# A change to a kernel

A Trainium2 kernel in raw Bass for eight cores. Each change is traced through the code before it is run; then its result is given, and at the end why.

## The inputs

The reference program's inputs, by name, type and shape, before any split over the cores:

~~~text
x: float32 [8, 224, 512]
ctx_1024: float32 [8, 750, 512]
L0_attn_Wq: float32 [512, 512]
L0_attn_Wkv_short: float32 [512, 1024]
L0_attn_Wkv_long: float32 [512, 1024]
L0_attn_Wo: float32 [512, 512]
L0_attn_mix_weight: float32 []
L0_attn_decay_factor: float32 []
L0_xattn_Wq: float32 [512, 512]
L0_xattn_Wkv: float32 [1024, 512]
L0_xattn_Wo: float32 [512, 512]
L0_ffn_router_w: float32 [512, 4]
L0_ffn_router_b: float32 [4]
L0_ffn_wq: float32 [4, 512, 512]
L0_ffn_bq: float32 [4, 512]
L0_ffn_wk: float32 [4, 512, 512]
L0_ffn_bk: float32 [4, 512]
L0_ffn_wv: float32 [4, 512, 512]
L0_ffn_bv: float32 [4, 512]
L0_ffn_wo: float32 [4, 512, 512]
L0_ffn_bo: float32 [4, 512]
~~~

## The kernel

This version passes the check below. Parts that the changes do not touch are left out, as marked.

~~~python
from contextlib import ExitStack
import concourse.bass as bass
from concourse import mybir
ALU = mybir.AluOpType
ACT = mybir.ActivationFunctionType
AX = mybir.AxisListType
F32 = mybir.dt.float32
F32R = mybir.dt.float32r
CORES, L, D, H, E, C = 8, 224, 512, 16, 4, 750
HD = D // H
T = L // 2
QT = L // T
KC = D // 128
M = KC
# ... lines 15 to 41 left out
def wait_read(eng, ring, job):
    eng.wait_ge(ring.freed(job), ring.at[job] // NA + 1)
# ... lines 44 to 73 left out
    for job in jobs:
# ... lines 75 to 77 left out
        for j, job in enumerate(jobs):
# ... lines 79 to 91 left out
def pe_channels(pe, ring, job, j, w, xnt, tiles=range(2)):
# ... lines 93 to 115 left out
    job = (p * R + r) * (M // 2) + j
# ... lines 117 to 162 left out
def pe_output(pe, ring, job, q, w, o):
    take_bank(pe, ring, job)
    pe_products(pe, ring.bank(job)[0:T, :],
                [([part[:, r, q * T:(q + 1) * T] for part in o], [part[:, r, :] for part in w])
                 for r in range(R)]).then_inc(ring.ready, 1)
# ... lines 168 to 183 left out
def dve_norm_rows(dve, normed, chain, c, q):
    veps, root, inv, rstd = (t[:, q:q + 1] for t in (c.veps, c.root, c.inv, c.rstd))
    c.normalised += 1
    chain.link(dve.bn_stats(c.stats[:, q, :], c.x_sb[:, q, :]))
    chain.link(dve.bn_aggr(c.mean_var[:, q, :], c.stats[:, q, :]))
    dve.tensor_scalar(veps, c.mean_var[:, q, 1:2], EPS, None, ALU.add).then_inc(c.root_in, 1)
    dve.wait_ge(c.root_out, c.normalised)
    chain.link(dve.reciprocal(inv, root))
    chain.link(dve.tensor_tensor(rstd, inv, inv, ALU.mult))
    chain.link(dve.tensor_tensor(rstd, rstd, veps, ALU.mult))
    chain.link(dve.tensor_scalar(rstd, rstd, -0.5, 1.5, ALU.mult, ALU.add))
    chain.link(dve.tensor_tensor(rstd, rstd, inv, ALU.mult))
    dve.tensor_scalar(c.xn[:, q, :], c.x_sb[:, q, :], c.mean_var[:, q, 0:1], rstd, ALU.subtract, ALU.mult
                      ).then_inc(normed, 1)
def dve_maxima(dve, g, st, n, p, r, j, neg_max):
    job = (p * R + r) * (M // 2) + j
# ... lines 200 to 207 left out
def dve_residual(dve, normed, chain, ring, stage, c):
    for q in range(QT):
        job = f"{stage}.out{q}"
        wait_done(dve, ring, job)
        dve.tensor_tensor(c.x_sb[:, q, :], c.x_sb[:, q, :], ring.bank(job)[0:T, :], ALU.add
# ... lines 213 to 215 left out
def dve_norm_groups(dve, g, chain, pv, recip, weighted, o_sb, factors, ahead_of):
    o_chain = Chain(dve, g.o_ready)
    for p in range(g.passes):
        for r in range(R):
# ... lines 220 to 225 left out
            dve.scalar_tensor_tensor(out=weighted[:] if p else o, in0=recip[:], scalar=factors[p],
                                     in1=bank[:, 0:L], op0=ALU.mult, op1=ALU.mult).then_inc(g.pv_free, 1)
            dve.wait_ge(g.pv_free, 3 + group)
            if p:
                o_chain.link(dve.tensor_tensor(o, o, weighted[:], ALU.add))
def dve_norm_split(dve, g, n, chain, o_chain, pv, recip, weighted, o_split, ahead_of):
    for r in range(R):
# ... lines 233 to 236 left out
        for span in spans:
            high, low = o_split[:, 0, r, span], o_split[:, 1, r, span]
            chain.link(dve.reciprocal(recip[:, span], bank[:, L:2 * L][:, span]))
            dve.tensor_tensor(high, recip[:, span], bank[:, span], ALU.mult)
            product = dve.tensor_tensor(weighted[:, span], recip[:, span], bank[:, span], ALU.mult)
# ... lines 242 to 246 left out
            o_chain.link(dve.tensor_tensor(low, weighted[:, span], high.bitcast(F32), ALU.subtract))
# ... lines 248 to 253 left out
def load_stack(eng, ready, r, stack, high, low, high_blocks, low_block):
    src = slice(HD * r, HD * (r + 1))
    for block in high_blocks:
        eng.dma_start(stack[HD * block:HD * (block + 1), r, :, :].bitcast(F32), high[src, :, :].bitcast(F32)
                      ).then_inc(ready, DMA)
    eng.dma_start(stack[HD * low_block:HD * (low_block + 1), r, :, :].bitcast(F32), low[src, :, :].bitcast(F32)
# ... lines 260 to 271 left out
class Common:
    def __init__(self, nc, ctx):
        def sb(name, shape, dt=F32):
            return ctx.enter_context(nc.sbuf_tensor(name, shape, dt))
# ... lines 276 to 279 left out
        self.x_sb = sb("x_sb", [T, QT, D])
# ... lines 281 to 289 left out
        self.router_w, self.router_bias = sb("router_w", [128, KC, E]), sb("router_bias", [T, E])
# ... lines 291 to 295 left out
        self.value_bias = sb("value_bias", [128, E, M])
# ... lines 297 to 301 left out
def attentions(nc, c, x_in, a_weights, mix, decay, dist_in, ident_in, ctx_in, x_weights, cos_in, sin_in, rot_in,
               e_weights, router_w, router_b, value_bias):
    with ExitStack() as ctx:
        def sb(name, shape, dt=F32, scope=ctx):
            return scope.enter_context(nc.sbuf_tensor(name, shape, dt))
# ... lines 307 to 314 left out
        at_join, at_norm = ["x.v0"], ["x.v1"]
        queries_x = ["x.q0", "x.q1"]
        at_stack, along_x = ["x.v2", "x.v3"], ["x.v4", "x.v5"]
        order = (["a.xnt0", "a.xnt1"] + split_a + values_a + along_scores + at_turn
                 + [job for jobs in along_tiles.values() for job in jobs] + at_join + ["a.out0", "a.out1"] + at_norm
                 + ["x.xnt0", "x.xnt1"] + queries_x + ["x.rq0", "x.rq1"] + at_stack
                 + along_x[:1] + ["x.max0"] + along_x[1:] + [f"x.max{r}" for r in range(1, R)] + ["x.out0", "x.out1"])
        turned = [job for job in order if job[:3] in ("x.r",) or job[2] == "r"]
        context_keys, turned_queries = ([job for job in turned if job[3] == what] for what in "kq")
        ring = BankRing(c.bank, order, new_sem, "ax")
# ... lines 325 to 371 left out
        with ExitStack() as early_scope:
            w_halves = [[sb(f"a_w_{half}{i}", [128, KC, D], F32R, early_scope) for half in ("high", "low")]
                        for i in range(2)]
            xnt_parts = [sb(f"a_xnt_{half}", [128, KC, L], F32R, early_scope) for half in ("high", "low")]
# ... lines 376 to 378 left out
        with ExitStack() as self_scope:
            w_values = {name: sb(f"a_w_{name}", [128, KC, D], F32, self_scope) for name in ("vs", "vl")}
            high = {name: sb(f"a_{name}_high", [128, M, L], F32R, self_scope) for name in names_a}
            low = {name: sb(f"a_{name}_low", [128, M, L], F32R, self_scope) for name in names_a}
# ... lines 383 to 422 left out
        x_order = [("job", k) for k in range(group_jobs + 2)] + [("turn", 0)]
        x_order += [("job", k) for k in range(group_jobs + 2, 2 * group_jobs)]
        first_mixed, mixed_tiles = 2 * group_jobs, (R - 2) * group_tiles
        for i in range(R * group_tiles):
            x_order.append(("tile", i))
            left = jobs_x - first_mixed
            jobs = [("job", first_mixed + k) for k in range(i * left // mixed_tiles, (i + 1) * left // mixed_tiles)
                    if i < mixed_tiles]
            pair = [("pair", i // 2 - 2)] * (i >= 4 and i % 2 == 0)
            x_order += jobs[:-1] + pair + [("values", i - 1)] * (i > 0) + jobs[-1:]
            r, t = divmod(i, group_tiles)
            if r < R - 1 and t == (0 if r == 0 else 1):
                x_order.append(("turn", r + 1))
        x_order += [("pair", R * group_tiles // 2 - 2), ("values", R * group_tiles - 1)]
# ... lines 437 to 442 left out
        with nc.Block() as block:
            @block.sync
            def _(sp):
                def load(to, source, sem):
                    sp.dma_start(to, source).then_inc(sem, DMA)
                for q in range(QT):
                    load(c.x_sb[:, q, :], x_in[q], x_loaded[q])
# ... lines 450 to 468 left out
                for r in range(R):
                    load_stack(sp, a.stack_ready[r], r, q_stack, high["q"], low["q"], *Q_BLOCKS)
                    load_stack(sp, a.stack_ready[r], r, k_stacks[0], high["ks"], low["ks"], *K_BLOCKS)
# ... lines 472 to 501 left out
            def _(pool):
# ... lines 503 to 508 left out
                for r in range(R):
                    load_stack(pool, long_ready[r], r, k_stacks[1], high["kl"], low["kl"], *K_BLOCKS)
                pool.wait_ge(tables_loaded, 3 * DMA)
                def cosines(job):
                    raw, _, cos_j, _, _ = rotated(job)
                    wait_done(pool, ring, job)
                    pool.tensor_tensor(raw, raw, cos_j, ALU.mult).then_inc(cos_ready, 1)
# ... lines 516 to 533 left out
                for k in range(x_pairs):
# ... lines 535 to 537 left out
                    pool.tensor_tensor(pair_space[k % len(pair_space)][0:CK], p_x[2 * k % x.slots][0:CK],
                                       p_x[(2 * k + 1) % x.slots][0:CK], ALU.add).then_inc(pair_added, 1)
            @block.scalar
            def _(act):
                act.sem_inc(a.exp_done, NST)
                def evacuate(job):
# ... lines 544 to 549 left out
                    if stage == "a" and what in names_a:
                        if what == "ks":
                            act.wait_ge(bias_ready, 1)
                        act.activation(high[what][:, 2 * j:2 * j + 2, :].rearrange("p c n -> p (c n)"),
# ... lines 554 to 629 left out
            def _(dve):
                chain = Chain(dve, a.dve_chain)
                dve.sem_inc(a.pv_free, 1)
                def sin_half(job):
# ... lines 634 to 638 left out
                    dve.tensor_tensor(blocks(sin_part[:, j % 2, 0:size], job), blocks(ring.bank(job)[:, 0:size], job),
                                      sin_j, ALU.mult).then_inc(ring.freed(job), 1)
                def rotate(job):
# ... lines 642 to 645 left out
                    dve.tensor_tensor(raw, raw, blocks(sin_part[:, j % 2, 0:size], job), ALU.add).then_inc(summed, 1)
# ... lines 647 to 655 left out
                chain.link(dve.tensor_scalar(slope[:], knobs[:, 1:2], -1.0, 1.0, ALU.mult, ALU.add))
                chain.link(dve.tensor_scalar(slope[:], slope[:], -1.0 / a.scale, None, ALU.mult))
                chain.link(dve.tensor_copy(slope_high[:], slope[:]))
                chain.link(dve.tensor_scalar(is_flat[:], slope[:], 0.0, None, ALU.is_equal))
                dve.tensor_tensor(key_scale[:], slope_high[:].bitcast(F32), is_flat[:], ALU.add)
                chain.link(dve.tensor_tensor(slope[:], slope[:], is_flat[:], ALU.add))
                chain.link(dve.reciprocal(exp_scale[:], slope[:]))
                chain.link(dve.tensor_tensor(exp_scale[:], exp_scale[:], key_scale[:], ALU.mult))
                chain.link(dve.tensor_copy(key_scale[:], exp_scale[:]))
                chain.link(dve.reciprocal(exp_scale[:], key_scale[:]))
                dve.tensor_scalar(exp_scale[:], exp_scale[:], a.scale, None, ALU.mult).then_inc(bias_ready, 1)
# ... lines 667 to 669 left out
                dve.tensor_scalar(diagonal[:], c.ident[0:T, 0:T], slope_high[0:T, 0:1].bitcast(F32), None, ALU.mult
# ... lines 671 to 682 left out
                for i, job in enumerate(split_a):
                    name, part = job[2:-1], slice(2 * int(job[-1]), 2 * int(job[-1]) + 2)
                    dve.wait_ge(a.high_ready, i + 1)
                    dve.scalar_tensor_tensor(
                        out=low[name][:, part, :].rearrange("p c n -> p (c n)"), in0=ring.bank(job)[:, 0:2 * L],
                        scalar=key_scale[:, 0:1] if name == "ks" else 1.0,
                        in1=high[name][:, part, :].rearrange("p c n -> p (c n)").bitcast(F32),
                        op0=ALU.mult, op1=ALU.subtract).then_inc(ring.freed(job), 1)
# ... lines 691 to 700 left out
                chain.link(dve.tensor_scalar(alpha[:, 0:1], alpha[:, 0:1], 1.0, None, ALU.add))
                chain.link(dve.reciprocal(alpha[:, 0:1], alpha[:, 0:1]))
                chain.link(dve.tensor_scalar(alpha[:, 1:2], alpha[:, 0:1], -1.0, 1.0, ALU.mult, ALU.add))
# ... lines 704 to 736 left out
                def divide(group):
                    dve.wait_ge(x.o_ready, len(halves) * (group + 1))
                    dve.tensor_tensor(o_sb[:, group, :], recip[:], c.pv[group % NPV][:, 0:L], ALU.mult
                                      ).then_inc(x.pv_free, 1)
                halves = [slice(q * T, (q + 1) * T) for q in range(QT)]
                for what, i in x_order:
# ... lines 743 to 748 left out
                    elif what == "turn":
# ... lines 750 to 758 left out
                for q, half in enumerate(halves):
                    invert(R - 1, half)
                    dve.wait_ge(x.o_ready, len(halves) * (R - 1) + (q + 1))
                    dve.tensor_tensor(o_sb[:, R - 1, half], recip[:, half], c.pv[(R - 1) % NPV][:, half], ALU.mult
# ... lines 763 to 765 left out
            def _(pe):
# ... lines 767 to 774 left out
                def step(job, k):
                    j, bank = int(job[-1]), ring.bank(job)
                    if k == 0:
# ... lines 778 to 780 left out
                        if job == "x.v0":
# ... lines 782 to 786 left out
                    if job[2] == "r" and job[3] == "q":
# ... lines 788 to 790 left out
                        last = True
                    elif job[2] == "r":
                        mm = pe.matmul(bank[:, 0:HALF], rot[:], k_raw[:, j // 2, (j % 2) * HALF:(j % 2 + 1) * HALF],
                                       start=True, stop=True)
                        last = True
                    elif job[2] == "k":
                        m, part = j // 2, slice((j % 2) * HALF, (j % 2 + 1) * HALF)
                        m, part = j // 2, slice((j % 2) * (C - CHUNK), (j % 2) * (C - CHUNK) + CHUNK)
                        last = k == KC - 1
                        mm = context_products(bank[:, 0:CHUNK], k, *[
                            [half[:, k, m * 128:(m + 1) * 128] for half in (x_high["k"], x_low["k"])],
                            [half[:, k, part] for half in (ctx_high, ctx_low)]])
                    else:
                        last = k == KC - 1
                        mm = context_products(bank[0:CK, :], k, *[
                            [half[:, k, j * CK:(j + 1) * CK] for half in (ctx_high, ctx_low)],
                            [half[:, k, :] for half in (x_high["v"], x_low["v"])]])
                    if last:
# ... lines 809 to 848 left out
                for q in range(QT):
                    pe_output(pe, ring, f"a.out{q}", q, [a_w["out"]], [o_sb])
# ... lines 851 to 870 left out
                def turn(r):
                    pe.wait_ge(x.score_read, (r + 1) * group_jobs)
                    take_bank(pe, ring, f"x.max{r}")
                    for q in range(QT):
                        mm = pe.transpose(ring.bank(f"x.max{r}")[0:M, q * T:(q + 1) * T],
                                          c.neg_max[:, 0, q, M * r:M * (r + 1)], c.ident[0:T, 0:T])
                    mm.then_inc(ring.ready, 1)
                def score_tile(i):
                    r, t = divmod(i, group_tiles)
                    if t == 0:
                        pe.wait_ge(x.max_in_stack, DMA * (r + 1))
                    if i == 0:
                        pe.wait_ge(x.score_read, first_mixed - 1)
                    elif i <= mixed_tiles:
                        pe.wait_ge(x.exp_done, i)
                    elif i == mixed_tiles + 1:
                        pe.wait_ge(x.score_read, jobs_x)
                    else:
                        pe.wait_ge(x.exp_done, i - 1)
                    for m in range(M):
                        mm = pe.matmul(c.st[tile_slot(i)][0:CK, m // 2, (m % 2) * L:(m % 2 + 1) * L],
                                       k_stack[0:x.rows[0], r, m, t * CK:(t + 1) * CK], q_stack[0:x.rows[0], r, m, :],
                                       start=True, stop=True)
                    mm.then_inc(x.st_ready, 1)
                def value_tile(i):
                    r, t = divmod(i, group_tiles)
                    pe.wait_ge(x.exp_done, i + 1)
                    if t == 0 and r >= NPV:
                        pe.wait_ge(x.pv_free, r - 1)
                    pe_value_products(pe, x, c.pv[r % NPV], r, t, c.ones, v, p_x[i % x.slots], i // 2 >= x_pairs)
                def sum_pair(k):
                    pe.wait_ge(pair_added, k + 1)
                    r, t = divmod(2 * k + 1, group_tiles)
                    for m in range(M):
                        mm = pe.matmul(c.pv[r % NPV][HD * m:HD * (m + 1), L:2 * L], c.ones[0:CK, :],
                                       pair_space[k % len(pair_space)][0:CK, m, :], start=False,
                                       stop=(t == group_tiles - 1), skip_group_check=True)
                    mm.then_inc(pair_summed, 1)
                pe.wait_ge(x_rows_set, DMA)
                for what, i in x_order:
                    if what == "job":
                        score_job(i)
                    elif what == "turn":
                        turn(i)
                    elif what == "tile":
                        score_tile(i)
                    elif what == "pair":
                        sum_pair(i)
                    else:
                        value_tile(i)
                pe.wait_ge(x_w_loaded["out"], DMA)
                pe.wait_ge(x.pv_free, R - 1)
                for q in range(QT):
                    pe.wait_ge(last_divided, q + 1)
                    pe_output(pe, ring, f"x.out{q}", q, [x_w["out"]], [o_sb])
                for q in range(QT):
                    pe.wait_ge(c.normed, q + 1)
                    for k in range(KC):
                        pe.transpose(c.st[0][:, k // 2, (k % 2) * L + q * T:(k % 2) * L + (q + 1) * T],
                                     c.xn[:, q, k * 128:(k + 1) * 128], c.ident[0:T, 0:T])
def load_expert_weight(eng, c, weights, j):
    e, i = WEIGHT_ORDER[j]
    slot = j % RAWS
    to, sem = c.w[:, RAW_SLOTS[slot], :, :], c.raw_loaded[slot]
    if i != OUT_WEIGHT:
        eng.dma_start(to, weights[i][e, :, :, :]).then_inc(sem, DMA)
        return
    for r in range(R):
        eng.dma_start(to[HD * r:HD * (r + 1), :, :],
                      weights[i][e, :, r, :].rearrange("(m d) n -> d m n", m=M)).then_inc(sem, DMA)
def experts(nc, c, weights, bq_in, bk_in, bo_in, out):
    with ExitStack() as ctx:
        def sb(name, shape, dt=F32):
            return ctx.enter_context(nc.sbuf_tensor(f"e_{name}", shape, dt))
        def new_sem(name):
            return ctx.enter_context(nc.semaphore(f"e_{name}"))
        last = E - 1
        pairs = M // 2
        turns = QT * pairs
        slots = 3
        scale = 0.5
# ... lines 952 to 961 stand in the diff
            order += [job for jobs in beside_scores[e] + beside_tiles[e] for job in jobs]
        order += [f"{last}.out0", f"{last}.out1"]
        ring = BankRing(c.bank, order, new_sem, "ring")
        loaded, raw_ready = new_sem("biases_loaded"), new_sem("raw_ready")
        split_high, split = new_sem("split_high"), new_sem("split")
        logits_ready, logits_read = new_sem("logits_ready"), new_sem("logits_read")
        shifted_ready, probs_ready = new_sem("shifted_ready"), new_sem("probs_ready")
        constants_set, picks_set = new_sem("constants_set"), new_sem("picks_set")
        mask_ready, diagonal_ready, gate_ready = new_sem("mask_ready"), new_sem("diagonal_ready"), new_sem("gate_ready")
        mask_spread, mask_copied = new_sem("mask_spread"), new_sem("mask_copied")
        w_rounded, w_ready = new_sem("w_rounded"), new_sem("w_ready")
        qk_ready, bo_added, stored = new_sem("qk_ready"), new_sem("bo_added"), new_sem("stored")
        score_ready, score_read = new_sem("score_ready"), new_sem("score_read")
        max_turned, max_copied = new_sem("max_turned"), new_sem("max_copied")
        st_ready, exp_done, p_used = new_sem("st_ready"), new_sem("exp_done"), new_sem("p_used")
        o_ready, last_divided, last_ready = new_sem("o_ready"), new_sem("last_divided"), new_sem("last_ready")
        chained = new_sem("dve_chain")
        w_high, w_low = (sb(f"w_{half}", [128, 4, KC, D], F32R) for half in ("high", "low"))
        xnt = sb("xnt", [128, 2, KC, L], F32R)
        raw = sb("raw", [128, KC, L])
# ... lines 982 to 988 stand in the diff
        bias = {"q": sb("bq", [128, E, M]), "k": sb("bk", [128, E, M])}
        bv, bo = c.value_bias, sb("bo", [T, E, D])
        shifted, probs, gate, mask = (sb(name, [T, E, QT]) for name in ("shifted", "probs", "gate", "mask"))
        logits = sb("logits", [T, E, QT])
        top, above = (sb(name, [T, QT]) for name in ("top", "above"))
        def scratch(i, columns=E * QT):
            return c.st[1][0:T, 0, i * E * QT:i * E * QT + columns]
        logits_too, rank, spread_mask = (scratch(i).rearrange("p (e t) -> p e t", e=E) for i in range(3))
        total = scratch(3, QT)
        one = sb("one", [T, 128])
        ones_row, diagonals = sb("ones_row", [T, 128], F32R), sb("diagonals", [T, E, QT, T], F32R)
        mask_row = sb("mask_row", [128, E, L], F32R)
        pick32, picks = sb("pick32", [128, HD]), sb("picks", [128, M, T], F32R)
        def halves_of_banks(ap):
            return ap.rearrange("p (a b) n -> p a (b n)", a=2)
        def per_token(ap):
            return ap.rearrange("p e t -> p t e")
        def over_tokens(ap):
            return ap.unsqueeze(1).broadcast_to([T, E, QT])
        def rows_of(r):
            return slice(HD * r, HD * (r + 1))
        o_last = raw
        last_parts = [(m, slice(0, L)) for m in range(M - 1)] + [(M - 1, slice(q * T, (q + 1) * T)) for q in range(QT)]
        with nc.Block() as block:
            @block.sync
            def _(sp):
                sp.dma_start(bias["q"][:], bq_in).then_inc(loaded, DMA)
                sp.dma_start(bias["k"][:], bk_in).then_inc(loaded, DMA)
                sp.dma_start(bo[:], bo_in.partition_broadcast(T)).then_inc(loaded, DMA)
                for j in range(RAWS_EARLY, len(WEIGHT_ORDER)):
                    if j >= RAWS:
                        sp.wait_ge(w_ready, j - RAWS + 1)
                    load_expert_weight(sp, c, weights, j)
                for q in range(QT):
                    wait_read(sp, ring, f"{last}.out{q}")
                    sp.dma_start(out[q], c.x_sb[:, q, :]).then_inc(stored, DMA)
                sp.wait_ge(stored, QT * DMA)
            @block.gpsimd
            def _(pool):
                pool.memset(neg_max[:], 0.0).then_inc(constants_set, 1)
                pool.memset(one[:], 1.0).then_inc(constants_set, 1)
                for j, (e, i) in enumerate(WEIGHT_ORDER[:-1]):
                    pool.wait_ge(w_rounded, j + 1)
                    pool.tensor_tensor(w_low[:, i], c.w[:, RAW_SLOTS[j % RAWS], :, :], w_high[:, i].bitcast(F32),
                                       ALU.subtract).then_inc(w_ready, 1)
            @block.scalar
            def _(act):
                def round_weight(e, i):
                    j = WEIGHT_ORDER.index((e, i))
                    if e > 0:
                        wait_done(act, ring, f"{e - 1}." + ("q1", "k1", "v1", "out1")[i])
                    act.wait_ge(c.raw_loaded[j % RAWS], raw_landed(j))
                    act.copy(w_high[:, i], c.w[:, RAW_SLOTS[j % RAWS], :, :]).then_inc(w_rounded, 1)
                def channels(job):
                    e, name, j = int(job[0]), job[2], int(job[3])
                    wait_done(act, ring, job)
                    for a in range(2):
                        m = 2 * j + a
                        ins = act.activation(qk[name][:, e % 2, m, :], ring.bank(job)[:, a * L:(a + 1) * L],
                                             ACT.Identity, bias=bias[name][:, e, m:m + 1])
                        if a == 0:
                            ins.then_inc(qk_ready, 1)
                    ins.then_inc(ring.freed(job), 1)
                def values(e, q):
                    job = f"{e}.v{q}"
                    wait_done(act, ring, job)
                    act.copy(v[:, e % 2, q, :], ring.bank(job)[0:T, :]).then_inc(ring.freed(job), 1)
                def add_value_bias(k):
                    m, span = last_parts[k]
                    act.wait_ge(last_divided, k + 1)
                    act.activation(o_last[:, m, span], o_last[:, m, span], ACT.Identity, bias=bv[:, last, m:m + 1]
                                   ).then_inc(last_ready, 1)
                def exps(e, i):
                    n = turns * e + i
                    act.wait_ge(st_ready, n + 1)
                    if n >= slots:
                        act.wait_ge(p_used, 2 * (n - slots + 1))
                    act.activation(p_sb[0:T, n % slots].rearrange("p r a n -> p r (a n)"), c.st_all[0:T, :, 0:2 * L],
                                   ACT.Exp, bias=mask[:, e, i % QT:i % QT + 1], scale=scale).then_inc(exp_done, 1)
                round_weight(0, 0)
                st = c.st[0][:, :, 0:2 * L]
                act.copy(halves_of_banks(raw[:]), st).then_inc(raw_ready, 1)
                act.copy(halves_of_banks(xnt[:, 0, :, :]), st).then_inc(split_high, 1)
                round_weight(0, 1)
                act.wait_ge(shifted_ready, 1)
                act.activation(probs[:], shifted[:], ACT.Exp).then_inc(probs_ready, 1)
                round_weight(0, 2)
                act.wait_ge(loaded, 3 * DMA)
                act.wait_ge(c.value_bias_loaded, DMA)
                channels("0.q0")
                channels("0.q1")
                round_weight(1, 0)
                channels("0.k0")
                channels("0.k1")
                round_weight(1, 1)
                for i in range(2):
# ... lines 1085 to 1095 stand in the diff
                    for j in range(turns):
                        for job in beside_scores[e][j]:
                            if job[2] in "qk":
                                channels(job)
                            elif job[2] == "v":
                                values(e, int(job[3]))
# ... lines 1102 to 1115 stand in the diff
            def _(dve):
                chain, o_chain = Chain(dve, chained), Chain(dve, o_ready)
                chain.link(dve.tensor_reduce(pick32[:], c.ident[:].rearrange("p (r d) -> p d r", r=R), AX.X, ALU.add))
                dve.tensor_copy(picks[:], pick32[:, 0:M].unsqueeze(2).broadcast_to([128, M, T])).then_inc(picks_set, 1)
                dve.wait_ge(split_high, 1)
                dve.tensor_tensor(halves_of_banks(xnt[:, 1, :, :]), c.st[0][:, :, 0:2 * L],
                                  halves_of_banks(xnt[:, 0, :, :]).bitcast(F32), ALU.subtract).then_inc(split, 1)
                dve.wait_ge(constants_set, 2)
                dve.tensor_copy(ones_row[:], one[:]).then_inc(picks_set, 1)
                dve.wait_ge(c.router_loaded, 2 * DMA)
                dve.wait_ge(logits_ready, 1)
                for q in range(QT):
                    ins = dve.tensor_tensor(logits[:, :, q:q + 1], c.pv[1][0:T, q * E:(q + 1) * E].unsqueeze(2),
                                            c.router_bias[:].unsqueeze(2), ALU.add)
                ins.then_inc(logits_read, 1)
                dve.wait_ge(logits_read, 1)
                dve.tensor_copy(logits_too, logits[:])
                chain.link(dve.tensor_reduce(top[:], per_token(logits[:]), AX.X, ALU.max))
                dve.tensor_tensor(shifted[:], logits_too, over_tokens(top[:]), ALU.subtract).then_inc(shifted_ready, 1)
                for e in range(E):
                    ins = dve.memset(rank[:, e, :], float(E - 1 - e))
                chain.link(ins)
                for i in range(E):
                    for j in range(i + 1, E):
                        chain.link(dve.tensor_tensor(above[:], logits[:, i, :], logits_too[:, j, :], ALU.is_ge))
                        dve.tensor_tensor(rank[:, j, :], rank[:, j, :], above[:], ALU.add)
                        chain.link(dve.tensor_tensor(rank[:, i, :], rank[:, i, :], above[:], ALU.subtract))
                chain.link(dve.tensor_scalar(rank, rank, 2.0, None, ALU.is_lt))
                chain.link(dve.tensor_scalar(spread_mask, rank, MASKED, -MASKED, ALU.mult, ALU.add))
                dve.tensor_tensor(diagonals[:].rearrange("p e q n -> p (e q) n"),
                                  c.ident[0:T, 0:T].unsqueeze(1).broadcast_to([T, E * QT, T]),
                                  scratch(2).unsqueeze(2).broadcast_to([T, E * QT, T]),
                                  ALU.mult).then_inc(diagonal_ready, 1)
                dve.tensor_copy(mask[:], spread_mask).then_inc(mask_ready, 1)
                dve.wait_ge(probs_ready, 1)
                chain.link(dve.tensor_reduce(total, per_token(probs[:]), AX.X, ALU.add))
                chain.link(dve.reciprocal(total, total))
                chain.link(dve.tensor_tensor(probs[:], probs[:], over_tokens(total), ALU.mult))
                dve.tensor_tensor(gate[:], probs[:], rank, ALU.mult).then_inc(gate_ready, 1)
                dve.wait_ge(gate_ready, 1)
                dve.wait_ge(loaded, 3 * DMA)
                dve.wait_ge(c.value_bias_loaded, DMA)
                def maxima(e, j):
                    pair, q = divmod(j, QT)
                    dve.wait_ge(score_ready, turns * e + j + 1)
                    dve.tensor_reduce(neg_max[:, q, :, 2 * pair:2 * pair + 2],
                                      c.st_all[0:T, :, 0:2 * L].rearrange("p r (a n) -> p r a n", a=2),
                                      AX.X, ALU.max, negate=True).then_inc(score_read, 1)
# ... lines 1164 to 1187 stand in the diff
                    chain.link(dve.tensor_tensor(bank[:, 0:L], recip[:], bank[:, 0:L], ALU.mult))
                    chain.link(dve.tensor_scalar(high, bank[:, 0:L], bv[:, e, m:m + 1], None, ALU.add))
                    o_chain.link(dve.scalar_tensor_tensor(out=low, in0=bank[:, 0:L], scalar=bv[:, e, m:m + 1],
                                                          in1=high.bitcast(F32), op0=ALU.add, op1=ALU.subtract))
                def divide_last(k):
                    m, span = last_parts[k]
                    bank = c.pv[m % NPV]
                    pair, a = divmod(m, 2)
                    dve.wait_ge(p_used, 2 * (turns * last + QT * (pair + 1) - 1) + a + 1)
                    chain.link(dve.reciprocal(recip[:, span], bank[:, L:2 * L][:, span]))
                    dve.tensor_tensor(o_last[:, m, span], recip[:, span], bank[:, span], ALU.mult
                                      ).then_inc(last_divided, 1)
                    dve.wait_ge(last_divided, k + 1)
                for e in range(E):
# ... lines 1202 to 1223 stand in the diff
                    add_output(last, q)
            @block.tensor
# ... lines 1226 to 1232 stand in the diff
                    pe.wait_ge(w_ready, WEIGHT_ORDER.index((e, i)) + 1)
                def do(job):
                    e, what, j = int(job[0]), job[2:-1], int(job[-1])
                    wait_weight(e, ["q", "k", "v", "out"].index(what))
                    if what == "v":
# ... lines 1238 to 1244 stand in the diff
                    pair, q = divmod(j, QT)
                    n = turns * e + j
                    if j == 0:
                        pe.wait_ge(gate_ready, 1)
                        pe.wait_ge(qk_ready, len(early) * (e + 1))
                        for job in early[1::2]:
                            wait_read(pe, ring, f"{e}.{job}")
                        if e:
                            pe.wait_ge(exp_done, n)
                    else:
                        pe.wait_ge(score_read, n)
                    for a in range(2):
                        m = 2 * pair + a
                        for r in range(R):
                            pe.matmul(c.st_all[0:T, r, a * L:(a + 1) * L],
                                      qk["q"][rows_of(r), e % 2, m, q * T:(q + 1) * T],
                                      qk["k"][rows_of(r), e % 2, m, :], start=True, stop=False)
                        for r in range(R):
                            mm = pe.matmul(c.st_all[0:T, r, a * L:(a + 1) * L], picks[rows_of(r), 0, :],
                                           mask_row[rows_of(r), e, :], start=False, stop=True)
                    mm.then_inc(score_ready, 1)
                def turn(e, pair):
                    pe.wait_ge(score_read, turns * e + QT * (pair + 1))
                    if pair:
                        pe.wait_ge(max_copied, pairs * e + pair)
                    elif e:
                        pe.wait_ge(o_ready, M * e - 1)
                    for q in range(QT):
                        mm = pe.transpose(c.pv[0][:, q * T:(q + 1) * T], neg_max[:, q].rearrange("p r d -> p (r d)"),
                                          c.ident[0:T, 0:T])
                    mm.then_inc(max_turned, 1)
                def score_tile(e, i):
                    pair, t = divmod(i, QT)
                    n = turns * e + i
                    if i == 0:
                        pe.wait_ge(max_copied, pairs * e + 1)
                        pe.wait_ge(score_read, turns * (e + 1))
                    else:
                        pe.wait_ge(exp_done, n)
                    if t == 0 and pair:
                        pe.wait_ge(max_copied, pairs * (e + 1))
                    for a in range(2):
                        m = 2 * pair + a
                        for r in range(R):
                            pe.matmul(c.st_all[0:T, r, a * L:(a + 1) * L],
                                      qk["k"][rows_of(r), e % 2, m, t * T:(t + 1) * T],
                                      qk["q"][rows_of(r), e % 2, m, :], start=True, stop=False)
                        for r in range(R):
                            mm = pe.matmul(c.st_all[0:T, r, a * L:(a + 1) * L], picks[rows_of(r), m, :],
                                           max_row[rows_of(r), pair, :], start=False, stop=True)
                    mm.then_inc(st_ready, 1)
                def value_tile(e, i):
                    pair, t = divmod(i, QT)
                    n = turns * e + i
                    if i == 0:
                        pe.wait_ge(max_copied, pairs * (e + 1))
                        for q in range(QT):
                            wait_read(pe, ring, f"{e}.v{q}")
                    pe.wait_ge(exp_done, n + 1)
                    for a in range(2):
                        m = 2 * pair + a
                        g = M * e + m
                        if t == 0 and e == last and pair:
                            pe.wait_ge(last_divided, m - NPV + 1)
                        elif t == 0 and g >= NPV:
                            pe.wait_ge(o_ready, g - NPV + 1)
                        for sums in range(2):
                            for r in range(R):
                                head = R * m + r
                                left = c.ones[0:T, :] if sums else v[:, e % 2, t, head * HD:(head + 1) * HD]
                                mm = pe.matmul(c.pv[m % NPV][rows_of(r), sums * L:(sums + 1) * L], left,
                                               p_sb[0:T, n % slots, r, a, :], start=(t == 0 and not sums),
                                               stop=(t == QT - 1), skip_group_check=True)
                        mm.then_inc(p_used, 1)
                pe.wait_ge(c.router_loaded, 2 * DMA)
                pe.wait_ge(raw_ready, 1)
                for q in range(QT):
                    mm = pe_products(pe, c.pv[1][0:T, q * E:(q + 1) * E],
                                     [([raw[:, k, q * T:(q + 1) * T]], [c.router_w[:, k, :]]) for k in range(KC)])
                mm.then_inc(logits_ready, 1)
# ... lines 1325 to 1333 left out
                do("0.v0")
                do("0.v1")
                pe.wait_ge(mask_copied, 2)
                def last_output(k):
                    m, span = last_parts[k]
                    pe.wait_ge(last_ready, k + 1)
                    for q in range(span.start // T, span.stop // T):
                        job = f"{last}.out{q}"
# ... lines 1342 to 1347 left out
                for e in range(E):
                    for j in range(turns):
                        if j == QT:
                            turn(e, 0)
                        scores(e, j)
                        if j == 0 and e:
                            value_tile(e - 1, turns - 1)
                        for job in beside_scores[e][j]:
                            do(job)
                    for i in range(turns):
                        score_tile(e, i)
                        if i == 0:
                            turn(e, 1)
                        for job in beside_tiles[e][i]:
# ... lines 1362 to 1367 left out
                value_tile(last, turns - 1)
                for k in range(2, len(last_parts)):
                    last_output(k)
def decoder_layer(nc, x, ctx_t, a_weights, mix, decay, dist, ident, x_weights, cos, sin, rot, router_w, router_b,
                  e_weights, bq, bk, bv, bo, out):
    with ExitStack() as ctx:
# ... lines 1374 to 1376 left out
        experts(nc, c, e_weights, bq, bk, bo, out)
def kernel(**inputs):
# ... lines 1379 to 1408 left out
    e_weights.append(shared("e_w_out", head_rows(get("L0_ffn_wo"))))
# ... lines 1410 to 1419 left out
    args = [
# ... lines 1421 to 1434 left out
        shared("bq", get("L0_ffn_bq").reshape(E, M, 128).transpose(2, 0, 1)),
        shared("bk", get("L0_ffn_bk").reshape(E, M, 128).transpose(2, 0, 1)),
        shared("bv", get("L0_ffn_bv")),
        shared("bo", get("L0_ffn_bo")),
# ... lines 1439 to 1443 left out
~~~

## The check

Each version is built for the chip and then run in the instruction-level simulator with its race detector on. The run must end, and the outputs must be finite and agree with the reference within bounds. A version can fail by a data race, a semaphore race, a deadlock, NaN or inf, wrong values, a read of memory that it has not written, or a refusal by the build. The simulator fills memory that was never written with NaN and refuses most reads of bytes that still belong to an earlier tile.

## Change 1, to the kernel above

~~~diff
--- before.py
+++ after.py
@@ -952,10 +952,10 @@
         early = ["q0", "q1", "k0", "k1"]
         beside_scores = [[[f"{e + 1}.{job}"] for job in early] for e in range(last)]
         beside_scores.append([[], [f"{last}.v0"], [f"{last}.v1"], [f"{last - 1}.out0"]])
-        beside_tiles = [[["1.v0"], ["1.v1"], [], []]]
+        beside_tiles = [[["1.v0"], [], [], ["1.v1"]]]
         for e in range(1, last - 1):
             beside_tiles.append([[f"{e - 1}.out0"], [f"{e - 1}.out1"], [f"{e + 1}.v0"], [f"{e + 1}.v1"]])
-        beside_tiles.append([[f"{last - 2}.out0"], [f"{last - 2}.out1"], [], []])
+        beside_tiles.append([[f"{last - 2}.out0"], [], [], [f"{last - 2}.out1"]])
         beside_tiles.append([[f"{last - 1}.out1"], [], [], []])
         order = [f"0.{job}" for job in early + ["v0", "v1"]]
         for e in range(E):
@@ -982,7 +982,7 @@
         qk = {name: sb(name, [128, 2, M, L]) for name in "qk"}
         v = sb("v", [T, 2, QT, D])
         p_sb = sb("p", [128, slots, R, 2, L])
-        o_split = sb("o_split", [128, 2, M, L], F32R)
+        o_split = sb("o_split", [128, 2, 2, M, L], F32R)
         recip = sb("recip", [128, L])
         neg_max = sb("neg_max", [T, QT, R, HD])
         max_row = sb("max_row", [128, pairs, L], F32R)
@@ -1085,11 +1085,11 @@
                     act.wait_ge(mask_spread, i + 1)
                     act.copy(mask_row[:, 2 * i:2 * i + 2, :].rearrange("p e n -> p (e n)"), c.pv[i][:, 0:2 * L]
                              ).then_inc(mask_copied, 1)
+                for q in range(QT):
+                    values(0, q)
                 round_weight(1, 2)
                 round_weight(0, 3)
                 act.wait_ge(mask_ready, 1)
-                for q in range(QT):
-                    values(0, q)
                 for e in range(E):
                     if 0 < e < last:
                         round_weight(e + 1, 2)
@@ -1102,14 +1102,13 @@
                         if j % QT == 1 and e + 2 < E:
                             round_weight(e + 2, j // QT)
                     for i in range(turns):
-                        if i == QT and e == 0:
-                            values(1, 0)
+                        if (e, i) in ((0, 1), (1, turns - 1)):
+                            values(e + 1, 0)
                         exps(e, i)
                         if i == QT - 1 and 0 < e < last:
                             round_weight(e, 3)
                         if i == turns - 1 and e < last - 1:
-                            for q in range(0 if e else 1, QT):
-                                values(e + 1, q)
+                            values(e + 1, 1)
                 for k in range(len(last_parts)):
                     add_value_bias(k)
             @block.vector
@@ -1164,24 +1163,25 @@
                 def max_rows(e, pair):
                     dve.wait_ge(max_turned, pairs * e + pair + 1)
                     dve.tensor_copy(max_row[:, pair, :], c.pv[0][:, 0:L]).then_inc(max_copied, 1)
-                def add_output_bias(e):
-                    for q in range(QT):
-                        if e:
-                            dve.wait_ge(bo_added, QT * (e - 1) + (q + 1))
-                        dve.scalar_tensor_tensor(out=c.x_sb[:, q, :], in0=bo[:, e, :], scalar=gate[:, e, q:q + 1],
-                                                 in1=c.x_sb[:, q, :], op0=ALU.mult, op1=ALU.add).then_inc(bo_added, 1)
+                def add_output_bias(e, q):
+                    if e:
+                        dve.wait_ge(bo_added, QT * (e - 1) + (q + 1))
+                    if e >= 3:
+                        wait_read(dve, ring, f"{e - 3}.out{q}")
+                    dve.scalar_tensor_tensor(out=c.x_sb[:, q, :], in0=bo[:, e, :], scalar=gate[:, e, q:q + 1],
+                                             in1=c.x_sb[:, q, :], op0=ALU.mult, op1=ALU.add).then_inc(bo_added, 1)
                 def add_output(e, q):
                     job = f"{e}.out{q}"
                     if e:
                         wait_read(dve, ring, f"{e - 1}.out{q}")
-                    dve.wait_ge(bo_added, QT * E)
+                    dve.wait_ge(bo_added, QT * min(e + 2, last) + (q + 1))
                     wait_done(dve, ring, job)
                     dve.scalar_tensor_tensor(out=c.x_sb[:, q, :], in0=ring.bank(job)[0:T, :],
                                              scalar=gate[:, e, q:q + 1], in1=c.x_sb[:, q, :],
                                              op0=ALU.mult, op1=ALU.add).then_inc(ring.freed(job), 1)
                 def divide(e, m):
                     bank = c.pv[m % NPV]
-                    high, low = o_split[:, 0, m, :], o_split[:, 1, m, :]
+                    high, low = o_split[:, e % 2, 0, m, :], o_split[:, e % 2, 1, m, :]
                     pair, a = divmod(m, 2)
                     dve.wait_ge(p_used, 2 * (turns * e + QT * (pair + 1) - 1) + a + 1)
                     chain.link(dve.reciprocal(recip[:], bank[:, L:2 * L]))
@@ -1202,22 +1202,30 @@
                     maxima(e, 0)
                     if e:
                         divide(e - 1, 2)
+                    else:
+                        add_output_bias(0, 0)
                     maxima(e, 1)
                     if e:
                         divide(e - 1, 3)
+                    else:
+                        add_output_bias(0, 1)
                     max_rows(e, 0)
                     maxima(e, 2)
+                    if e < last:
+                        add_output_bias(e + 1, 0)
                     maxima(e, 3)
+                    if e < last:
+                        add_output_bias(e + 1, 1)
                     max_rows(e, 1)
-                    if e == 0:
-                        for other in range(E):
-                            add_output_bias(other)
-                    else:
-                        for q in range(QT):
-                            add_output(e - 1, q)
+                    if e:
+                        add_output(e - 1, 0)
+                    if e and e != last - 1:
+                        add_output(e - 1, 1)
                     if e < last:
                         divide(e, 0)
                         divide(e, 1)
+                    if e == last - 1:
+                        add_output(e - 1, 1)
                 for k in range(len(last_parts)):
                     divide_last(k)
                 for q in range(QT):
@@ -1226,7 +1234,7 @@
             def _(pe):
                 w = [[half[:, i, :, :] for half in (w_high, w_low)] for i in range(4)]
                 xnt_parts = [xnt[:, half, :, :] for half in range(2)]
-                o_parts = [o_split[:, half, :, :] for half in range(2)]
+                o_parts = [[o_split[:, turn, half, :, :] for half in range(2)] for turn in range(2)]
                 last_weight = WEIGHT_ORDER.index((last, OUT_WEIGHT))
                 w_last = c.w[:, RAW_SLOTS[last_weight % RAWS], :, :]
                 def wait_weight(e, i):
@@ -1238,7 +1246,7 @@
                         pe_values(pe, ring, job, j, w[2], xnt_parts, T)
                     elif what == "out":
                         pe.wait_ge(o_ready, M * e + M)
-                        pe_output(pe, ring, job, j, w[3], o_parts)
+                        pe_output(pe, ring, job, j, w[3], o_parts[e % 2])
                     else:
                         pe_channels(pe, ring, job, j, w["qk".index(what)], xnt_parts)
                 def scores(e, j):
~~~

### Trace

1. The hunks, in order.
 - `beside_tiles`: `1.v1` moves from tile 1 to tile 3 of expert 0, and `{last - 2}.out1` moves from tile 1 to tile 3 of its expert.
 - `o_split` gains a leading dimension of 2 in SBUF.
 - Scalar engine: `values(0, q)` moves ahead of `round_weight(1, 2)` and `round_weight(0, 3)`.
 - Scalar engine: `values(1, 0)` moves before `exps(0, 1)`, `values(2, 0)` before `exps(1, 3)`, and `values(e + 1, 1)` stays at the end of the tiles.
 - Vector engine: `add_output_bias` takes one `q` and gains a wait, the `bo_added` threshold in `add_output` changes, and `divide` writes half `e % 2`.
 - Vector engine loop: biases are spread over the experts, and `add_output(e - 1, 1)` moves behind two divides when `e == last - 1`.
 - Tensor engine: `o_parts` becomes a list indexed by `e % 2`.

2. Constants: E = 4, last = 3, M = 4, T = 112, QT = 2, pairs = 2, turns = 4, slots = 3. The new `beside_tiles` is:
 - e=0: `[1.v0] [] [] [1.v1]`
 - e=1 (the single trip of `range(1, 2)`): `[0.out0] [0.out1] [2.v0] [2.v1]`
 - e=2: `[1.out0] [] [] [1.out1]`
 - e=3: `[2.out1] [] [] []`
 
 The flattened `order` is the same as before, so ring indices and banks do not move. Only the place on the tensor queue changes.

3. `o_split`. Each partition grows by 2·4·224·4 = 7168 bytes. The total cannot be formed from the printed lines. Can `divide(2, 0)` overwrite half 0 while `0.out1` reads it? The vector engine has already run `add_output(0, 1)`, whose `wait_done(dve, ring, job)` covers `0.out1`. Half 1 gets only expert 1 and expert 3's slot, and `divide` is not called for expert 3 (`divide_last` writes `o_last`). `high` and `low` are still [128, 224], and `o_parts[e % 2]` is what `pe_output` slices. Closed.

4. `values(0, q)` moved up. It waits for `0.v0` and `0.v1`, which the tensor queue issues before its `pe.wait_ge(mask_copied, 2)`. The mask copies precede `values` on the scalar queue, and `round_weight(0, 2)` comes earlier still. `round_weight(1, 2)` waits for `0.v1` in any case. No cycle appears.

5. `bo_added`. Increments run (0,0), (0,1), (1,0), (1,1) in expert 0's trip, (2,0), (2,1) in expert 1's, and (3,0), (3,1) in expert 2's. Is every rewrite of `x_sb[:, q]` ordered?
 - Bias (1,0) waits for 1, (2,0) for 3, and (3,0) for 5.
 - `add_output(0, 0)` waits for 2·2+1 = 5, which is bias (2,0), and `add_output(0, 1)` waits for 6.
 - Bias (3,0) also does `wait_read` of `0.out0`, the intervening writer.
 - `add_output(1, 0)` waits for 7, bias (3,0), and then `add_output(2, 0)` waits for `1.out0` to be read.
 - For the last expert `min(5, 3)` again gives 7 and 8.
 
 All increments come from one queue. The Trainium skill states that the vector queue is strict FIFO, and the explicit waits cover the same-engine write-after-write besides. Closed.

6. Expert 0's tiles. The tensor queue issues `score_tile(0, 0)`, `turn(0, 1)`, `1.v0`, then `score_tile(0, 1)` behind `exp_done` 1. The scalar queue runs `exps(0, 0)`, `values(1, 0)`, `exps(0, 1)`. `1.v0` needs nothing from `exps(0, 1)`. At tile 3, `score_tile(0, 3)` needs `exp_done` 3, given by `exps(0, 2)`, then `1.v1` follows, and `values(1, 1)` is behind `exps(0, 3)`. Progress holds.

7. Expert 1's tiles. `values(2, 0)` stands before `exps(1, 3)`. `2.v0` is issued at tile 2, behind `score_tile(1, 2)`, which needs `exp_done` 6, from `exps(1, 1)`. After `exps(1, 1)` stands `round_weight(1, 3)`, which waits for `0.out1`. That job is at tile 1, behind `score_tile(1, 1)`, which needs `exp_done` 5, from `exps(1, 0)`. So the rounding can pass, `exps(1, 2)` runs, and the rest follows.

8. Expert 2's tiles, with the same question: does `round_weight(2, 3)` still see its job? The line is `if i == QT - 1 and 0 < e < last: round_weight(e, 3)`. With i=1 and e=2 it runs after `exps(2, 1)` and before `exps(2, 2)`. Inside it, `wait_done(act, ring, f"{e - 1}." + ("q1", "k1", "v1", "out1")[i])` with e=2, i=3 names `1.out1`.

9. Where does the tensor queue issue `1.out1`? In `for i in range(turns)` it runs `score_tile(e, i)` first, and then the jobs in `beside_tiles[e][i]`. By step 2, `1.out1` sits at i=3, so it stands behind `score_tile(2, 3)`. That tile has i ≠ 0 and does `pe.wait_ge(exp_done, n)` with n = 4·2+3 = 11. The eleventh increment of `exp_done` is that of `exps(2, 2)` (n = 10).

10. The chain closes:
 - The scalar queue, after ten exponentials, waits in `round_weight(2, 3)` for `1.out1`.
 - The tensor queue can finish `score_tile(2, 2)` (`exp_done` 10) and then waits in `score_tile(2, 3)` for `exp_done` 11.
 - `exp_done` 11 is `exps(2, 2)`, queued on the scalar engine behind the waiting rounding.
 
 Can either pass in another way? `exp_done` is incremented only in `exps`. The body of `wait_done` is not printed, but it has to await that ring job's result, and `1.out1` follows `1.out0` in `order` with the later jobs behind it on the same tensor queue. The Trainium skill states that scalar and tensor queues run matmuls and activations in program order, with only weight loads pulled ahead, and that a sequencer wait holds what follows. Before the diff `1.out1` stood at tile 1, needing only `exp_done` 9, so the rounding could pass.

11. Remaining place: `add_output(1, 1)` behind `divide(2, 0)` and `divide(2, 1)`. These wait for `p_used` 19 and 20, from `value_tile(2, 1)`; its call lies in left-out lines. Even if they pass, the vector engine then waits for `1.out1` and gives the scalar or tensor engine nothing that breaks the chain.

12. Weighing. The bias spread, the doubled `o_split` and the moved value copies close on printed waits. The moved `1.out1` forms a two-engine cycle between `round_weight(2, 3)` and `score_tile(2, 3)` that does not depend on timing, so the run should stop in expert 2's tiles. The forecast is a deadlock.

Verdict before the run: it deadlocks (chance of passing: 3 in 100).

### Result

The version deadlocked.

~~~text
DeadlockException: Deadlock detected!
simulate(): machine quiescent with 47 timeline(s) still parked — deadlock:
  core 0 I-2309: parked on SemWait { wait: SyncWait { sync_type: semaphore, id: 192, ant_name: Some("e_ring_bank_free0"), wait_mode: sem_ge_imm, wait_value: Some(16), wait_reg: None }, receive_overhead_ns: 0 }
  core 0 I-2346: parked on SemWait { wait: SyncWait { sync_type: semaphore, id: 209, ant_name: Some("e_w_rounded"), wait_mode: sem_ge_imm, wait_value: Some(15), wait_reg: None }, receive_overhead_ns: 35 }
  core 0 I-2486: parked on SemWait { wait: SyncWait { sync_type: semaphore, id: 191, ant_name: Some("e_ring_bank_ready"), wait_mode: sem_ge_imm, wait_value: Some(26), wait_reg: None }, receive_overhead_ns: 4 }
  core 0 I-2745: parked on SemWait { wait: SyncWait { sync_type: semaphore, id: 191, ant_name: Some("e_ring_bank_ready"), wait_mode: sem_ge_imm, wait_value: Some(26), wait_reg: None }, receive_overhead_ns: 7 }
  core 0 I-3997: parked on SemWait { wait: SyncWait { sync_type: semaphore, id: 219, ant_name: Some("e_exp_done"), wait_mode: sem_ge_imm, wait_value: Some(11), wait_reg: None }, receive_overhead_ns: 29 }
[cut]
~~~

## Trying a fix

Steps 8 to 10 found it. `e_ring_bank_ready` 26 is `1.out1`, `e_w_rounded` 15 follows `round_weight(2, 3)`, and `e_exp_done` 11 needs `exps(2, 2)`. With `1.out1` kept at tile 3, that rounding must follow the exponentials which admit the tile.

~~~diff
--- before.py
+++ after.py
@@ -1106,5 +1106,5 @@
                             values(e + 1, 0)
                         exps(e, i)
-                        if i == QT - 1 and 0 < e < last:
+                        if i == (turns - 1 if e == last - 1 else QT - 1) and 0 < e < last:
                             round_weight(e, 3)
                         if i == turns - 1 and e < last - 1:
~~~

Now `exps(2, 2)` precedes the rounding, so `score_tile(2, 3)` and `1.out1` can run. Expert 1 keeps its place, and no other rounding follows `exps(2, 1)`, so the weight order holds. `2.out0` waits for `w_ready` 15, but only in expert 3's scores, after `scores(3, 3)`. The vector queue reaches `add_output(1, 1)` through two divides that tile 1's values feed. The left-out placement of `value_tile` is the main risk; the build already accepted the larger `o_split`. A pass is likely. Chance of passing: 88 in 100.

The patched version passed the check.

The pass confirms that `1.out1` can stay on tile 3 once `round_weight(2, 3)` follows `exps(2, 3)`. The patch cures the cycle. It gives up the rounding's place ahead of expert 2's last two exponentials; following `exps(2, 2)` would already break the cycle (not run). The place of `value_tile` was a guess at left-out lines. The bias spread and the doubled `o_split` passed only together with the rest, and the patched version was not run on a chip.

## Why change 1 failed

The deciding rule comes from the code and the skill pages: the scalar and tensor queues issue in program order, and a wait holds what follows. Before the change the awaited job stood on a tile whose threshold the exponentials ahead of the rounding already met. Timing plays no part in the cycle, so a chip would hang too (not run).

The trace in hindsight. The forecast was right. Steps 8 to 10 decided it and hold. Recounting gives the same 7168 bytes, thresholds 5, 6, 7 and 8 for `bo_added`, 19 and 20 for `p_used`, and 9 for the old tile 1. Steps 10 and 11 leaned on the unprinted body of `wait_done` and the unprinted calls of `value_tile`; the place of `1.out1` in `order` fits step 10's reading of `wait_done`. The deadlock left the `o_split`, bias and `values` closings unexercised beyond that point. The patched version ran through them to the end and passed.

To carry over. When a job moves later in one queue, list every wait on that job in the other queues, and check that nothing queued behind such a wait is needed by what now precedes the job.
